# A change to a kernel

A Trainium2 kernel in raw Bass. Each change is traced through the code before it is run; then its result is given, and at the end why.

## The inputs

From the reference program:

~~~python
kernel_name = 'mk_dlrm_tower_d1_rec_r8_5cd529'
~~~

The reference program's inputs, by name, type and shape:

~~~text
r_dense_features: float32 [2048, 128]
ids: int32 [2048, 26]
tbl_0: float32 [12500, 128]
tbl_1: float32 [1250, 128]
tbl_2: float32 [1250, 128]
tbl_3: float32 [12500, 128]
tbl_4: float32 [125000, 128]
tbl_5: float32 [1250, 128]
tbl_6: float32 [1250, 128]
tbl_7: float32 [12500, 128]
tbl_8: float32 [12500, 128]
tbl_9: float32 [12500, 128]
tbl_10: float32 [1000, 128]
tbl_11: float32 [12500, 128]
tbl_12: float32 [12500, 128]
tbl_13: float32 [1000, 128]
tbl_14: float32 [1250, 128]
tbl_15: float32 [12500, 128]
tbl_16: float32 [1250, 128]
tbl_17: float32 [1000, 128]
tbl_18: float32 [1250, 128]
tbl_19: float32 [1000, 128]
tbl_20: float32 [1250, 128]
tbl_21: float32 [1000, 128]
tbl_22: float32 [1250, 128]
tbl_23: float32 [1000, 128]
tbl_24: float32 [1000, 128]
tbl_25: float32 [1250, 128]
W_top1: float32 [607, 512]
b_top1: float32 [512]
W_top2: float32 [512, 256]
b_top2: float32 [256]
W_top3: float32 [256, 1]
~~~

## The kernel

This version passes the check below.

~~~python
import numpy as np
import concourse.bass as bass
from concourse import mybir
from contextlib import ExitStack
F32 = mybir.dt.float32
F32R = mybir.dt.float32r
I32 = mybir.dt.int32
ALU = mybir.AluOpType
ACT = mybir.ActivationFunctionType
P = 128
D = 128
BATCH = 2048
TILES = BATCH // P
LAST = TILES - 1
JT = 2
BLOCKS = TILES // JT
BS = JT * P
N_TABLES = 26
SMALL = (10, 13, 17, 19, 21, 23, 24, 25)
SMALL_ROWS = (1000,) * 7 + (1250,)
LARGE = tuple(f for f in range(N_TABLES) if f not in SMALL)
CP = 125
CH = tuple(r // CP for r in SMALL_ROWS)
CH_AT = tuple(sum(CH[:k]) for k in range(len(CH)))
MAX_CH = max(CH)
NS, NG = len(SMALL), len(LARGE)
SLOTS = 1 + NS + NG
ORDER = (0,) + tuple(1 + f for f in SMALL) + tuple(1 + f for f in LARGE)
LOOKUPS = BLOCKS * NS
GS = 4
GROUPS = P // GS
BANK = 512
SEGS = 4
SEG_GROUPS = GROUPS // SEGS
BANK_GROUPS = 4
SEG_BANKS = SEG_GROUPS // BANK_GROUPS
W = P // GS
FT = P * W
OWN = (GS - 1) * W + SLOTS
FEAT_TILES = 4
TB = 4
CHUNK = tuple((g, min(TB, NG - g)) for g in range(0, NG, TB))
NC = len(CHUNK)
SLOTS_OF_ROWS = 6
TURNS_AT = ((0,), (1,), (2,), tuple(range(3, NC)))
PAIRS = SLOTS * (SLOTS - 1) // 2
DELTAS = PAIRS // SLOTS
XW = SLOTS + DELTAS
PC = 3
PR = PAIRS // PC
H1, H2 = 512, 256
N1, N2 = H1 // P, H2 // P
WHOLE_FIRST = (1, 3, 5, 7)
WANTED = 8
DENSE = 4
def lookup_at(t, s):
    u = SEGS * (t % 2) + s
    return (t // 2 + 1) * NS + u if u < NS and t // 2 + 1 < BLOCKS else None
def arrivals(q):
    return sum(16 * CHUNK[i % NC][1] for i in range(q % SLOTS_OF_ROWS, q + 1, SLOTS_OF_ROWS))
def tower_program(nc, gather_ids, small_ids, dense_cols, dense_rows, small_tables, large_tables,
                  w_pairs, w_dense, w_dense2, w2, w3, b1, b2, y):
    ctx = ExitStack()
    with ctx:
        def sb(name, shape, dt=F32):
            return ctx.enter_context(nc.sbuf_tensor(name, shape, dt))
        def sem(name):
            return ctx.enter_context(nc.semaphore(name))
        rows = sb("rows", [P, SLOTS_OF_ROWS, TB * D])
        feats = sb("feats", [P, FEAT_TILES * FT])
        onehot = [sb(f"onehot{i}", [CP, MAX_CH, BS], F32R) for i in range(2)]
        table_hi = sb("table_hi", [CP, sum(CH) * D], F32R)
        table_lo = sb("table_lo", [CP, sum(CH) * D], F32R)
        wanted = [sb(f"wanted{i}", [P, BS], I32) for i in range(WANTED)]
        row_no_i = sb("row_no_i", [CP, sum(sorted(set(CH)))], I32)
        row_no = sb("row_no", [CP, sum(sorted(set(CH)))])
        one = sb("one", [CP, 1])
        ids = sb("ids", [P, TILES, NG], I32)
        ident = sb("ident", [P, P])
        diag = [sb(f"diag{i}", [P, GROUPS * SLOTS]) for i in range(2)]
        table = sb("table", [P, W * XW])
        pairs = sb("pairs", [P, PAIRS])
        pairs_t = sb("pairs_t", [PR, PC * P])
        dense = [sb(f"dense{i}", [P, P]) for i in range(DENSE)]
        w1_sb = sb("w1_sb", [P, (PC + 1) * H1])
        w_add = sb("w_add", [P, H1])
        w2_sb = sb("w2_sb", [P, N1 * H2])
        w3_sb = sb("w3_sb", [P, N2])
        b1_sb = sb("b1_sb", [P, N1])
        b2_sb = sb("b2_sb", [P, N2])
        h1 = sb("h1", [P, N1 * P])
        h2 = sb("h2", [P, N2 * P])
        y_sb = sb("y_sb", [1, 2 * P])
        turn = [ctx.enter_context(nc.psum_tensor(f"turn{i}", [P, BANK], F32)) for i in range(2)]
        prod = [ctx.enter_context(nc.psum_tensor(f"prod{i}", [P, SEG_BANKS * BANK], F32)) for i in range(2)]
        look = ctx.enter_context(nc.psum_tensor("look", [P, BANK], F32))
        mlp = ctx.enter_context(nc.psum_tensor("mlp", [P, BANK], F32))
        ids_first_in = sem("ids_first_in")
        ids_rest_in = sem("ids_rest_in")
        gathered = [sem(f"gathered{i}") for i in range(SLOTS_OF_ROWS)]
        wanted_in = [sem(f"wanted_in{i}") for i in range(WANTED)]
        raw_in = [sem(f"raw_in{i}") for i in range(NS)]
        dense_in = [sem(f"dense_in{i}") for i in range(DENSE)]
        w_dense_in = sem("w_dense_in")
        w_in = sem("w_in")
        w1_ready = sem("w1_ready")
        ident_zero = sem("ident_zero")
        ident_ready = sem("ident_ready")
        row_no_made = sem("row_no_made")
        one_made = sem("one_made")
        diag_ready = sem("diag_ready")
        row_no_ready = sem("row_no_ready")
        pads_ready = sem("pads_ready")
        hi_ready = [sem(f"hi_ready{i}") for i in range(NS)]
        lo_ready = [sem(f"lo_ready{i}") for i in range(NS)]
        onehot_ready = sem("onehot_ready")
        look_full = sem("look_full")
        look_read = sem("look_read")
        turn_full = sem("turn_full")
        turn_read = sem("turn_read")
        dense_placed = sem("dense_placed")
        prod_full = sem("prod_full")
        prod_read = sem("prod_read")
        table_made = sem("table_made")
        table_wrapped = sem("table_wrapped")
        pairs_made = sem("pairs_made")
        pairs_turned = sem("pairs_turned")
        pairs_t_ready = sem("pairs_t_ready")
        l1_full = sem("l1_full")
        h1_ready = sem("h1_ready")
        l2_full = sem("l2_full")
        h2_ready = sem("h2_ready")
        l3_full = sem("l3_full")
        y_ready = sem("y_ready")
        y_stored = [sem(f"y_stored{i}") for i in range(2)]
        tail_l1_full = sem("tail_l1_full")
        tail_h1_ready = [sem(f"tail_h1_ready{i}") for i in range(2)]
        tail_l2_full = sem("tail_l2_full")
        tail_h2_ready = [sem(f"tail_h2_ready{i}") for i in range(2)]
        def slots_of(t):
            return feats[:, t % FEAT_TILES * FT:(t % FEAT_TILES + 1) * FT].rearrange("d (b w) -> d w b", w=W)
        def raw_table(k):
            if CH[k] == MAX_CH:
                return table[0:CP, 0:CH[k] * D]
            return feats[0:CP, 2 * FT + k * CH[k] * D:2 * FT + (k + 1) * CH[k] * D]
        def part_of(part, k):
            return part[:, CH_AT[k] * D:(CH_AT[k] + CH[k]) * D]
        def row_nos_at(h):
            return sum(x for x in set(CH) if x < h)
        def tail_bank(n):
            return prod[n // SEG_BANKS][:, (n % SEG_BANKS) * BANK:(n % SEG_BANKS) * BANK + P]
        def look_bank(v):
            return mlp if v < NS and v % 2 else look
        block = ctx.enter_context(nc.Block())
        @block.sync
        def _(sp):
            def load_wanted(v):
                if v >= WANTED:
                    sp.wait_ge(onehot_ready, v - WANTED + 1)
                sp.dma_start(wanted[v % WANTED][:, :],
                             small_ids[v // NS:v // NS + 1, v % NS, :].broadcast_to([P, BS]))\
                    .then_inc(wanted_in[v % WANTED], 16)
            def load_table(k):
                src = small_tables[k].rearrange("(p c) d -> p (c d)", c=CH[k])
                for a, b in ((0, 112), (112, CP)):
                    sp.dma_start(raw_table(k)[a:b, :], src[a:b, :]).then_inc(raw_in[k], 16)
            def load_dense(t):
                if t >= DENSE:
                    sp.wait_ge(l1_full, t - DENSE + 1)
                sp.dma_start(dense[t % DENSE][:, :], dense_rows[t]).then_inc(dense_in[t % DENSE], 16)
            def store_result(t):
                sp.wait_ge(y_ready, t + 1)
                sp.dma_start(y[t:t + 1, :], y_sb[:, (t % 2) * P:(t % 2 + 1) * P]).then_inc(y_stored[t % 2], 16)
            for k in range(NS):
                load_wanted(k)
                load_table(k)
                if k == 3:
                    load_dense(0)
            sp.dma_start(w1_sb[:, PC * H1:], w_dense).then_inc(w_dense_in, 16)
            sp.dma_start(w_add[:, :], w_dense2).then_inc(w_dense_in, 16)
            for v in range(NS, NS + WANTED - 1):
                load_wanted(v)
            load_dense(1)
            sp.dma_start(w1_sb[0:PR, 0:PC * H1].rearrange("p (c n) -> p c n", c=PC),
                         w_pairs.rearrange("c p n -> p c n")).then_inc(w_in, 16)
            sp.dma_start(w2_sb[:, :].rearrange("p (c n) -> p c n", c=N1),
                         w2.rearrange("(c p) n -> p c n", c=N1)).then_inc(w_in, 16)
            sp.dma_start(w3_sb[:, :], w3).then_inc(w_in, 16)
            sp.dma_start(b1_sb[:, :], b1).then_inc(w_in, 16)
            sp.dma_start(b2_sb[:, :], b2).then_inc(w_in, 16)
            for t in range(TILES):
                for s in range(SEGS):
                    v = lookup_at(t, s)
                    if v is not None and v + WANTED - 1 < LOOKUPS:
                        load_wanted(v + WANTED - 1)
                    if s == 1 and t + 2 < TILES:
                        load_dense(t + 2)
                    if s == 1 and t >= 2:
                        store_result(t - 2)
            store_result(TILES - 2)
            store_result(TILES - 1)
            for i in range(2):
                sp.wait_ge(y_stored[i], 16 * TILES // 2)
        @block.gpsimd
        def _(gp):
            for h in sorted(set(CH)):
                gp.iota(row_no_i[:, row_nos_at(h):row_nos_at(h) + h], pattern=[[1, h]], base=0, channel_multiplier=h)\
                    .then_inc(row_no_made, 1)
            gp.memset(ident[:, :], 0.0).then_inc(ident_zero, 1)
            gp.wait_ge(ident_zero, 1)
            gp.affine_select(out=ident[:, :], in_=ident[:, :], compare_op=ALU.not_equal, fill=1.0,
                             base=0, pattern=[[-1, P]], channel_multiplier=1).then_inc(ident_ready, 1)
            gp.wait_ge(ids_first_in, 16)
            for t in range(TILES):
                if t == 1:
                    gp.wait_ge(ids_rest_in, 16)
                for k, (g, m) in enumerate(CHUNK):
                    q = NC * t + k
                    if q >= SLOTS_OF_ROWS:
                        gp.wait_ge(turn_full, q - SLOTS_OF_ROWS + 1)
                    for f in range(m):
                        gp.indirect_dma_start(rows[:, q % SLOTS_OF_ROWS, f * D:(f + 1) * D], None, large_tables[g + f],
                                              bass.IndirectOffsetOnAxis(ap=ids[:, t, g + f:g + f + 1], axis=0))\
                            .then_inc(gathered[q % SLOTS_OF_ROWS], 16)
        @block.scalar
        def _(act):
            def round_table(k):
                act.wait_ge(raw_in[k], 32)
                nc.scalar.activation(part_of(table_hi, k), raw_table(k), ACT.Copy).then_inc(hi_ready[k], 1)
            def empty_lookup(v):
                act.wait_ge(look_full, v + 1)
                if v == NS:
                    act.wait_ge(pads_ready, FEAT_TILES)
                at = v // NS % 2 * JT * FT
                nc.scalar.activation(feats[:, at:at + JT * FT].rearrange("d (b w) -> d w b", w=W)[:, 1 + v % NS, :],
                                     look_bank(v)[:, 0:BS], ACT.Copy)\
                    .then_inc(look_read, 1)
            def empty_turn(t, k):
                q, (g, m) = NC * t + k, CHUNK[k]
                act.wait_ge(turn_full, q + 1)
                nc.scalar.activation(slots_of(t)[:, 1 + NS + g:1 + NS + g + m, :],
                                     turn[q % 2][:, 0:m * P].rearrange("d (f b) -> d f b", f=m), ACT.Copy)\
                    .then_inc(turn_read, 1)
            def place_dense(t):
                act.wait_ge(dense_in[t % DENSE], 16 * (t // DENSE + 1))
                nc.scalar.activation(slots_of(t)[:, 0, :].rearrange("d (n s) -> d n s", s=GS),
                                     dense[t % DENSE][:, :].rearrange("d (s n) -> d n s", s=GS), ACT.Copy)\
                    .then_inc(dense_placed, 1)
            def read_products(t, s):
                act.wait_ge(prod_full, SEGS * t + s + 1)
                if s == 0 and t >= 2:
                    act.wait_ge(table_made, t - 1)
                for i in range(GS):
                    last = nc.scalar.activation(
                        diag[t % 2][W * i:W * i + SLOTS, s * SEG_GROUPS * SLOTS:(s + 1) * SEG_GROUPS * SLOTS],
                        prod_part(prod[s % 2], i), ACT.Copy)
                last.then_inc(prod_read, 1)
            def copy_pairs(t, bank=mlp):
                act.wait_ge(pairs_turned, t + 1)
                nc.scalar.activation(pairs_t[:, :], bank[0:PR, 0:PC * P], ACT.Copy).then_inc(pairs_t_ready, 1)
            def copy_result(t):
                act.wait_ge(l3_full, t + 1)
                if t >= 2:
                    act.wait_ge(y_stored[t % 2], 16 * (t // 2))
                nc.scalar.activation(y_sb[:, (t % 2) * P:(t % 2 + 1) * P], mlp[0:1, 0:P], ACT.Copy).then_inc(y_ready, 1)
            act.dma_start(ids[:, 0, :], gather_ids[0]).then_inc(ids_first_in, 16)
            act.dma_start(ids[:, 1:, :], gather_ids[1:].rearrange("t p n -> p t n")).then_inc(ids_rest_in, 16)
            act.wait_ge(one_made, 1)
            nc.scalar.activation(y_sb[0:1, 0:1], one[0:1, :], ACT.Relu)
            round_table(0)
            round_table(2)
            empty_lookup(0)
            round_table(1)
            empty_lookup(1)
            round_table(4)
            empty_lookup(2)
            empty_turn(0, 0)
            round_table(3)
            empty_lookup(3)
            place_dense(0)
            round_table(6)
            empty_lookup(4)
            empty_turn(0, 1)
            round_table(5)
            empty_lookup(5)
            empty_turn(0, 2)
            empty_lookup(6)
            empty_turn(0, 3)
            round_table(7)
            empty_lookup(7)
            empty_turn(0, 4)
            act.wait_ge(diag_ready, 2)
            for t in range(LAST):
                for s in range(SEGS):
                    read_products(t, s)
                    if s == 0 and t >= 2:
                        copy_result(t - 2)
                    if t + 1 < TILES:
                        for k in TURNS_AT[s]:
                            empty_turn(t + 1, k)
                        if s == 1:
                            place_dense(t + 1)
                    if (v := lookup_at(t, s)) is not None:
                        empty_lookup(v)
                    if s == 1 and t >= 1:
                        copy_pairs(t - 1)
            read_products(LAST, 0)
            copy_result(LAST - 2)
            read_products(LAST, 1)
            copy_pairs(LAST - 1)
            read_products(LAST, 2)
            read_products(LAST, 3)
            act.wait_ge(l1_full, LAST)
            for n in range(N1):
                last = nc.scalar.activation(h1[:, n * P:(n + 1) * P], mlp[:, n * P:(n + 1) * P], ACT.Relu,
                                            bias=b1_sb[:, n:n + 1])
            last.then_inc(h1_ready, 1)
            copy_pairs(LAST, look)
            for n in range(0, N1, 2):
                act.wait_ge(tail_l1_full, n + 1)
                nc.scalar.activation(h1[:, n * P:(n + 1) * P], tail_bank(n), ACT.Relu, bias=b1_sb[:, n:n + 1])\
                    .then_inc(tail_h1_ready[0], 1)
            copy_result(LAST - 1)
            act.wait_ge(tail_l2_full, 1)
            nc.scalar.activation(h2[:, 0:P], turn[0][:, 0:P], ACT.Relu, bias=b2_sb[:, 0:1])\
                .then_inc(tail_h2_ready[0], 1)
            copy_result(LAST)
        @block.vector
        def _(dve):
            def one_hot(v):
                dve.wait_ge(wanted_in[v % WANTED], 16 * (v // WANTED + 1))
                if v >= 2:
                    dve.wait_ge(look_full, v - 1)
                h = CH[v % NS]
                for c in range(row_nos_at(h), row_nos_at(h) + h):
                    made = nc.vector.tensor_scalar(onehot[v % 2][:, c - row_nos_at(h), :], wanted[v % WANTED][0:CP, :],
                                                   row_no[:, c:c + 1], None, ALU.is_equal)
                made.then_inc(onehot_ready, 1)
            def second_part(k):
                dve.wait_ge(hi_ready[k], 1)
                nc.vector.tensor_tensor(part_of(table_lo, k), raw_table(k), part_of(table_hi, k).bitcast(F32),
                                        ALU.subtract).then_inc(lo_ready[k], 1)
            def make_table(t):
                dve.wait_ge(prod_read, SEGS * (t + 1))
                if t:
                    dve.wait_ge(pairs_made, t)
                by_row = table[:, :].rearrange("p (i x) -> p i x", x=XW)
                nc.vector.transpose(by_row[:, :, 0:SLOTS].rearrange("p i j -> p j i"),
                                    diag[t % 2][:, :].rearrange("p (n j) -> p j n", j=SLOTS)).then_inc(table_made, 1)
                dve.wait_ge(table_made, t + 1)
                wrapped = slice(SLOTS - DELTAS, SLOTS)
                nc.vector.tensor_copy(by_row[:, wrapped, SLOTS:XW], by_row[:, wrapped, 0:DELTAS])\
                    .then_inc(table_wrapped, 1)
                dve.wait_ge(table_wrapped, t + 1)
                if t:
                    dve.wait_ge(pairs_turned, t)
                after = bass.AP(tensor=table[:, :].tensor, offset=1, ap=[[W * XW, P], [XW + 1, SLOTS], [1, DELTAS]])
                nc.vector.tensor_copy(pairs[:, :].rearrange("p (i k) -> p i k", k=DELTAS), after)\
                    .then_inc(pairs_made, 1)
            def finish(out, bank, bias, n):
                return nc.vector.tensor_scalar(out[:, n * P:(n + 1) * P], bank, bias[:, n:n + 1], 0.0, ALU.add, ALU.max)
            def finish_first_layer(t):
                dve.wait_ge(l1_full, t + 1)
                for n in range(N1):
                    last = finish(h1, mlp[:, n * P:(n + 1) * P], b1_sb, n)
                last.then_inc(h1_ready, 1)
            def finish_second_layer(t):
                dve.wait_ge(l2_full, t + 1)
                for n in range(N2):
                    last = finish(h2, mlp[:, n * P:(n + 1) * P], b2_sb, n)
                last.then_inc(h2_ready, 1)
            for i in range(2):
                nc.vector.memset(slots_of(i)[:, SLOTS:W, :], 0.0).then_inc(pads_ready, 1)
            nc.vector.memset(one[:, :], 1.0).then_inc(one_made, 1)
            dve.wait_ge(row_no_made, len(set(CH)))
            nc.vector.tensor_copy(row_no[:, :], row_no_i[:, :]).then_inc(row_no_ready, 1)
            dve.wait_ge(row_no_ready, 1)
            for k in range(NS):
                one_hot(k)
                if k not in WHOLE_FIRST:
                    second_part(k)
            second_part(1)
            one_hot(NS)
            second_part(3)
            second_part(5)
            second_part(7)
            for k in range(NS):
                dve.wait_ge(lo_ready[k], 1)
            dve.wait_ge(look_full, NS)
            for i in range(2, FEAT_TILES):
                nc.vector.memset(slots_of(i)[:, SLOTS:W, :], 0.0).then_inc(pads_ready, 1)
            for i in range(2):
                nc.vector.memset(diag[i][:, :], 0.0).then_inc(diag_ready, 1)
            dve.wait_ge(w_dense_in, 32)
            nc.vector.tensor_tensor(w1_sb[:, PC * H1:], w1_sb[:, PC * H1:], w_add[:, :], ALU.add).then_inc(w1_ready, 1)
            for t in range(TILES):
                for s in range(SEGS):
                    v = lookup_at(t, s)
                    if v is not None and v + 1 < LOOKUPS:
                        one_hot(v + 1)
                    if s == 0 and t >= 1:
                        make_table(t - 1)
                        if t == 1:
                            dve.wait_ge(w_in, 5 * 16)
                    if s == 2 and 1 <= t < LAST:
                        finish_first_layer(t - 1)
                    if s == 3 and 1 <= t < LAST:
                        finish_second_layer(t - 1)
            make_table(LAST)
            finish_second_layer(LAST - 1)
            for n in range(1, N1, 2):
                dve.wait_ge(tail_l1_full, n + 1)
                finish(h1, tail_bank(n), b1_sb, n).then_inc(tail_h1_ready[1], 1)
            dve.wait_ge(tail_l2_full, 2)
            finish(h2, turn[1][:, 0:P], b2_sb, 1).then_inc(tail_h2_ready[1], 1)
        @block.tensor
        def _(pe):
            def look_up(v):
                k = v % NS
                if v == k and k in WHOLE_FIRST:
                    pe.wait_ge(raw_in[k], 32)
                elif v == k or v == NS + k and k in WHOLE_FIRST:
                    pe.wait_ge(hi_ready[k], 1)
                    pe.wait_ge(lo_ready[k], 1)
                pe.wait_ge(onehot_ready, v + 1)
                if v >= NS:
                    pe.wait_ge(look_read, v)
                elif v >= 2:
                    pe.wait_ge(look_read, v - 1)
                if v == k and k in WHOLE_FIRST:
                    for c in range(CH[k]):
                        last = nc.tensor.matmul(look_bank(v)[:, 0:BS], raw_table(k)[:, c * D:(c + 1) * D],
                                                onehot[v % 2][:, c, :].bitcast(F32), start=(c == 0), stop=(c == CH[k] - 1))
                else:
                    for c in range(CH[k]):
                        for part in (table_hi, table_lo):
                            last = nc.tensor.matmul(look_bank(v)[:, 0:BS], part_of(part, k)[:, c * D:(c + 1) * D],
                                                    onehot[v % 2][:, c, :], start=(c == 0 and part is table_hi),
                                                    stop=(c == CH[k] - 1 and part is table_lo))
                last.then_inc(look_full, 1)
            def turn_rows(t, k):
                q, (g, m) = NC * t + k, CHUNK[k]
                pe.wait_ge(gathered[q % SLOTS_OF_ROWS], arrivals(q))
                if q >= 2:
                    pe.wait_ge(turn_read, q - 1)
                for f in range(m):
                    last = nc.tensor.transpose(turn[q % 2][:, f * P:(f + 1) * P],
                                               rows[:, q % SLOTS_OF_ROWS, f * D:(f + 1) * D], ident[:, :])
                last.then_inc(turn_full, 1)
            def products(t, s):
                m = SEGS * t + s
                if m == 2 * SEGS:
                    pe.wait_ge(pads_ready, FEAT_TILES)
                if s == 0:
                    pe.wait_ge(turn_read, NC * (t + 1))
                    pe.wait_ge(look_read, NS * (t // 2 + 1))
                    pe.wait_ge(dense_placed, t + 1)
                if m >= 2:
                    pe.wait_ge(prod_read, m - 1)
                for g in range(SEG_GROUPS):
                    at = t % FEAT_TILES * FT + (s * SEG_GROUPS + g) * P
                    own = feats[:, at:at + OWN]
                    group = feats[:, at:at + P]
                    to = (g // BANK_GROUPS) * BANK + (g % BANK_GROUPS) * GS * SLOTS
                    last = nc.tensor.matmul(prod[s % 2][0:OWN, to:to + GS * SLOTS], own,
                                            group.rearrange("d (s w) -> d s w", w=W)[:, :, 0:SLOTS],
                                            start=True, stop=True)
                last.then_inc(prod_full, 1)
            def turn_pairs(t, bank=mlp):
                pe.wait_ge(pairs_made, t + 1)
                if t and bank is mlp:
                    pe.wait_ge(y_ready, t)
                for c in range(PC):
                    last = nc.tensor.transpose(bank[0:PR, c * P:(c + 1) * P], pairs[:, c * PR:(c + 1) * PR], ident[:, :])
                last.then_inc(pairs_turned, 1)
            def first_layer(t):
                pe.wait_ge(pairs_t_ready, t + 1)
                pe.wait_ge(dense_in[t % DENSE], 16 * (t // DENSE + 1))
                for n in range(N1):
                    for c in range(PC):
                        nc.tensor.matmul(mlp[:, n * P:(n + 1) * P], w1_sb[0:PR, c * H1 + n * P:c * H1 + (n + 1) * P],
                                         pairs_t[:, c * P:(c + 1) * P], start=(c == 0), stop=False)
                    last = nc.tensor.matmul(mlp[:, n * P:(n + 1) * P],
                                            w1_sb[:, PC * H1 + n * P:PC * H1 + (n + 1) * P],
                                            dense[t % DENSE][:, :], start=False, stop=True)
                last.then_inc(l1_full, 1)
            def second_layer(t):
                pe.wait_ge(h1_ready, t + 1)
                for n in range(N2):
                    for c in range(N1):
                        last = nc.tensor.matmul(mlp[:, n * P:(n + 1) * P],
                                                w2_sb[:, c * H2 + n * P:c * H2 + (n + 1) * P],
                                                h1[:, c * P:(c + 1) * P], start=(c == 0), stop=(c == N1 - 1))
                last.then_inc(l2_full, 1)
            def third_layer(t):
                pe.wait_ge(h2_ready, t + 1)
                for c in range(N2):
                    last = nc.tensor.matmul(mlp[0:1, 0:P], w3_sb[:, c:c + 1], h2[:, c * P:(c + 1) * P],
                                            start=(c == 0), stop=(c == N2 - 1))
                last.then_inc(l3_full, 1)
            pe.wait_ge(ident_ready, 1)
            pe.wait_ge(pads_ready, 2)
            for k in range(NS):
                look_up(k)
                if 1 <= k <= NC:
                    turn_rows(0, k - 1)
            for t in range(LAST):
                for s in range(SEGS):
                    products(t, s)
                    if s == 0 and t >= 2:
                        third_layer(t - 2)
                    if t + 1 < TILES:
                        for k in TURNS_AT[s]:
                            turn_rows(t + 1, k)
                    if (v := lookup_at(t, s)) is not None:
                        look_up(v)
                    if t == 1 and s == 1:
                        pe.wait_ge(w1_ready, 1)
                        pe.wait_ge(w_in, 5 * 16)
                    if s == 1 and t >= 1:
                        turn_pairs(t - 1)
                    if s == 2 and t >= 1:
                        first_layer(t - 1)
                    if s == 3 and t >= 1:
                        second_layer(t - 1)
            products(LAST, 0)
            third_layer(LAST - 2)
            products(LAST, 1)
            turn_pairs(LAST - 1)
            products(LAST, 2)
            products(LAST, 3)
            first_layer(LAST - 1)
            last_dense = dense[LAST % DENSE]
            pe.wait_ge(dense_in[LAST % DENSE], 16 * TILES // DENSE)
            pe.wait_ge(prod_read, SEGS * TILES)
            for n in range(N1):
                nc.tensor.matmul(tail_bank(n), w1_sb[:, PC * H1 + n * P:PC * H1 + (n + 1) * P], last_dense[:, :],
                                 start=True, stop=False)
            turn_pairs(LAST, look)
            second_layer(LAST - 1)
            pe.wait_ge(pairs_t_ready, TILES)
            for n in range(N1):
                for c in range(PC):
                    last = nc.tensor.matmul(tail_bank(n), w1_sb[0:PR, c * H1 + n * P:c * H1 + (n + 1) * P],
                                            pairs_t[:, c * P:(c + 1) * P], start=False, stop=(c == PC - 1))
                last.then_inc(tail_l1_full, 1)
            third_layer(LAST - 1)
            for n in range(N2):
                for c in range(N1):
                    pe.wait_ge(tail_h1_ready[c % 2], c // 2 + 1)
                    last = nc.tensor.matmul(turn[n][:, 0:P], w2_sb[:, c * H2 + n * P:c * H2 + (n + 1) * P],
                                            h1[:, c * P:(c + 1) * P], start=(c == 0), stop=(c == N1 - 1))
                last.then_inc(tail_l2_full, 1)
            pe.wait_ge(y_ready, LAST)
            for c in range(N2):
                pe.wait_ge(tail_h2_ready[c], 1)
                last = nc.tensor.matmul(mlp[0:1, 0:P], w3_sb[:, c:c + 1], h2[:, c * P:(c + 1) * P],
                                        start=(c == 0), stop=(c == N2 - 1))
            last.then_inc(l3_full, 1)
def prod_part(buf, i):
    return buf[W * i:W * i + SLOTS, :].rearrange("p (k r) -> p k r", k=SEG_BANKS)[:, :, 0:BANK_GROUPS * GS * SLOTS]\
        .rearrange("p k (g r) -> p k g r", g=BANK_GROUPS)[:, :, :, i * SLOTS:(i + 1) * SLOTS]
def kernel(**inputs):
    import concourse.bacc as bacc
    from concourse import mybir as _mybir
    from concourse.bass_utils import run_bass_kernel_spmd
    arr = {k: np.ascontiguousarray(v) for k, v in inputs.items()}
    ids, x, w1 = arr["ids"], arr["r_dense_features"], arr["W_top1"]
    by_column = ids.reshape(TILES, GS, GROUPS, N_TABLES).transpose(0, 2, 1, 3).reshape(TILES, P, N_TABLES)
    x_column = x.reshape(TILES, GS, GROUPS, D).transpose(0, 2, 1, 3).reshape(BLOCKS, BS, D)
    first = np.arange(SLOTS).repeat(DELTAS)
    second = (first + np.tile(np.arange(1, DELTAS + 1), SLOTS)) % SLOTS
    a, c = np.array(ORDER)[first], np.array(ORDER)[second]
    lo, hi = np.minimum(a, c), np.maximum(a, c)
    pair_row = D + lo * SLOTS - lo * (lo + 1) // 2 + hi - lo - 1
    feeds = {
        "gather_ids": by_column[:, :, list(LARGE)],
        "small_ids": by_column.reshape(BLOCKS, BS, N_TABLES)[:, :, list(SMALL)].transpose(0, 2, 1),
        "dense_cols": x_column.transpose(0, 2, 1),
        "dense_rows": x.reshape(TILES, P, D).transpose(0, 2, 1),
        **{f"tbl_{f}": arr[f"tbl_{f}"] for f in range(N_TABLES)},
        "w_pairs": w1[pair_row].reshape(PC, PR, H1),
        "w_dense": w1[:D],
        "w_dense2": w1[D + PAIRS:],
        "w2": arr["W_top2"],
        "w3": arr["W_top3"].reshape(N2, P).T,
        "b1": arr["b_top1"].reshape(N1, P).T,
        "b2": arr["b_top2"].reshape(N2, P).T,
    }
    feeds = {f"in_{k}": np.ascontiguousarray(v) for k, v in feeds.items()}
    nc = bacc.Bacc("TRN2", target_bir_lowering=False, num_devices=1)
    ap = {k: nc.dram_tensor(k, v.shape, _mybir.dt.from_np(v.dtype), kind="ExternalInput").ap()
          for k, v in feeds.items()}
    y = nc.dram_tensor("out_y", (TILES, P), F32, kind="ExternalOutput").ap()
    tower_program(nc, ap["in_gather_ids"], ap["in_small_ids"], ap["in_dense_cols"], ap["in_dense_rows"],
                  [ap[f"in_tbl_{f}"] for f in SMALL], [ap[f"in_tbl_{f}"] for f in LARGE],
                  ap["in_w_pairs"], ap["in_w_dense"], ap["in_w_dense2"], ap["in_w2"], ap["in_w3"],
                  ap["in_b1"], ap["in_b2"], y)
    r = run_bass_kernel_spmd(nc, [feeds], core_ids=[0])
    return r.results[0]["out_y"].reshape(BATCH, 1)
~~~

## The check

Each version is built for the chip and then run in the instruction-level simulator with its race detector on. The run must end, and the outputs must be finite and agree with the reference within bounds. A version can fail by a data race, a semaphore race, a deadlock, NaN or inf, wrong values, a read of memory that it has not written, or a refusal by the build. The simulator fills memory that was never written with NaN and refuses most reads of bytes that still belong to an earlier tile. The race detector takes semaphore waits and drains, with what follows from them, as order. Queue order serves between TensorE's matmuls and transposes, except in the row-tile case below; on another engine it does not order a compute instruction's write after an earlier compute instruction's read, whatever the distance. It also counts as data races, when nothing orders them, two engines on one PSUM bank and 32-partition quadrant, reads included; two matmuls from different row tiles of one tiling mode into one bank and quadrant; and two Pool instructions in which different Q7 cores both read or both write the same 16 partitions, the cores being counted from each operand's start partition. A wait on an engine's compute instruction covers its earlier compute instructions. Most reads of SBUF or PSUM bytes last written under another tensor's name are refused, padding included.

## Change 1, to the kernel above

~~~diff
--- before.py
+++ after.py
@@ -31,9 +31,9 @@
 GROUPS = P // GS
 BANK = 512
 SEGS = 4
-SEG_GROUPS = GROUPS // SEGS
 BANK_GROUPS = 4
-SEG_BANKS = SEG_GROUPS // BANK_GROUPS
+HALVES = GROUPS // BANK_GROUPS
+PRODS = 3
 W = P // GS
 FT = P * W
 OWN = (GS - 1) * W + SLOTS
@@ -92,8 +92,8 @@
         h2 = sb("h2", [P, N2 * P])
         y_sb = sb("y_sb", [1, 2 * P])
         turn = [ctx.enter_context(nc.psum_tensor(f"turn{i}", [P, BANK], F32)) for i in range(2)]
-        prod = [ctx.enter_context(nc.psum_tensor(f"prod{i}", [P, SEG_BANKS * BANK], F32)) for i in range(2)]
-        look = ctx.enter_context(nc.psum_tensor("look", [P, BANK], F32))
+        prod = [ctx.enter_context(nc.psum_tensor(f"prod{i}", [P, BANK], F32)) for i in range(PRODS)]
+        look = [ctx.enter_context(nc.psum_tensor(f"look{i}", [P, BANK], F32)) for i in range(2)]
         mlp = ctx.enter_context(nc.psum_tensor("mlp", [P, BANK], F32))
         ids_first_in = sem("ids_first_in")
         ids_rest_in = sem("ids_rest_in")
@@ -148,9 +148,7 @@
         def row_nos_at(h):
             return sum(x for x in set(CH) if x < h)
         def tail_bank(n):
-            return prod[n // SEG_BANKS][:, (n % SEG_BANKS) * BANK:(n % SEG_BANKS) * BANK + P]
-        def look_bank(v):
-            return mlp if v < NS and v % 2 else look
+            return (prod[n] if n < PRODS else look[1])[:, 0:P]
         block = ctx.enter_context(nc.Block())
         @block.sync
         def _(sp):
@@ -233,7 +231,7 @@
                     act.wait_ge(pads_ready, FEAT_TILES)
                 at = v // NS % 2 * JT * FT
                 nc.scalar.activation(feats[:, at:at + JT * FT].rearrange("d (b w) -> d w b", w=W)[:, 1 + v % NS, :],
-                                     look_bank(v)[:, 0:BS], ACT.Copy)\
+                                     look[v % 2][:, 0:BS], ACT.Copy)\
                     .then_inc(look_read, 1)
             def empty_turn(t, k):
                 q, (g, m) = NC * t + k, CHUNK[k]
@@ -246,14 +244,15 @@
                 nc.scalar.activation(slots_of(t)[:, 0, :].rearrange("d (n s) -> d n s", s=GS),
                                      dense[t % DENSE][:, :].rearrange("d (s n) -> d n s", s=GS), ACT.Copy)\
                     .then_inc(dense_placed, 1)
-            def read_products(t, s):
-                act.wait_ge(prod_full, SEGS * t + s + 1)
-                if s == 0 and t >= 2:
+            def read_products(t, h):
+                m = HALVES * t + h
+                act.wait_ge(prod_full, m + 1)
+                if h == 0 and t >= 2:
                     act.wait_ge(table_made, t - 1)
                 for i in range(GS):
                     last = nc.scalar.activation(
-                        diag[t % 2][W * i:W * i + SLOTS, s * SEG_GROUPS * SLOTS:(s + 1) * SEG_GROUPS * SLOTS],
-                        prod_part(prod[s % 2], i), ACT.Copy)
+                        diag[t % 2][W * i:W * i + SLOTS, h * BANK_GROUPS * SLOTS:(h + 1) * BANK_GROUPS * SLOTS],
+                        prod_part(prod[m % PRODS], i), ACT.Copy)
                 last.then_inc(prod_read, 1)
             def copy_pairs(t, bank=mlp):
                 act.wait_ge(pairs_turned, t + 1)
@@ -292,7 +291,8 @@
             act.wait_ge(diag_ready, 2)
             for t in range(LAST):
                 for s in range(SEGS):
-                    read_products(t, s)
+                    read_products(t, 2 * s)
+                    read_products(t, 2 * s + 1)
                     if s == 0 and t >= 2:
                         copy_result(t - 2)
                     if t + 1 < TILES:
@@ -305,17 +305,21 @@
                     if s == 1 and t >= 1:
                         copy_pairs(t - 1)
             read_products(LAST, 0)
+            read_products(LAST, 7)
             copy_result(LAST - 2)
-            read_products(LAST, 1)
+            read_products(LAST, 4)
+            read_products(LAST, 7)
             copy_pairs(LAST - 1)
-            read_products(LAST, 2)
-            read_products(LAST, 3)
+            read_products(LAST, 4)
+            read_products(LAST, 5)
+            read_products(LAST, 6)
+            read_products(LAST, 7)
             act.wait_ge(l1_full, LAST)
             for n in range(N1):
                 last = nc.scalar.activation(h1[:, n * P:(n + 1) * P], mlp[:, n * P:(n + 1) * P], ACT.Relu,
                                             bias=b1_sb[:, n:n + 1])
             last.then_inc(h1_ready, 1)
-            copy_pairs(LAST, look)
+            copy_pairs(LAST, look[0])
             for n in range(0, N1, 2):
                 act.wait_ge(tail_l1_full, n + 1)
                 nc.scalar.activation(h1[:, n * P:(n + 1) * P], tail_bank(n), ACT.Relu, bias=b1_sb[:, n:n + 1])\
@@ -341,7 +345,7 @@
                 nc.vector.tensor_tensor(part_of(table_lo, k), raw_table(k), part_of(table_hi, k).bitcast(F32),
                                         ALU.subtract).then_inc(lo_ready[k], 1)
             def make_table(t):
-                dve.wait_ge(prod_read, SEGS * (t + 1))
+                dve.wait_ge(prod_read, HALVES * (t + 1))
                 if t:
                     dve.wait_ge(pairs_made, t)
                 by_row = table[:, :].rearrange("p (i x) -> p i x", x=XW)
@@ -423,18 +427,16 @@
                     pe.wait_ge(hi_ready[k], 1)
                     pe.wait_ge(lo_ready[k], 1)
                 pe.wait_ge(onehot_ready, v + 1)
-                if v >= NS:
-                    pe.wait_ge(look_read, v)
-                elif v >= 2:
+                if v >= 2:
                     pe.wait_ge(look_read, v - 1)
                 if v == k and k in WHOLE_FIRST:
                     for c in range(CH[k]):
-                        last = nc.tensor.matmul(look_bank(v)[:, 0:BS], raw_table(k)[:, c * D:(c + 1) * D],
+                        last = nc.tensor.matmul(look[v % 2][:, 0:BS], raw_table(k)[:, c * D:(c + 1) * D],
                                                 onehot[v % 2][:, c, :].bitcast(F32), start=(c == 0), stop=(c == CH[k] - 1))
                 else:
                     for c in range(CH[k]):
                         for part in (table_hi, table_lo):
-                            last = nc.tensor.matmul(look_bank(v)[:, 0:BS], part_of(part, k)[:, c * D:(c + 1) * D],
+                            last = nc.tensor.matmul(look[v % 2][:, 0:BS], part_of(part, k)[:, c * D:(c + 1) * D],
                                                     onehot[v % 2][:, c, :], start=(c == 0 and part is table_hi),
                                                     stop=(c == CH[k] - 1 and part is table_lo))
                 last.then_inc(look_full, 1)
@@ -447,22 +449,22 @@
                     last = nc.tensor.transpose(turn[q % 2][:, f * P:(f + 1) * P],
                                                rows[:, q % SLOTS_OF_ROWS, f * D:(f + 1) * D], ident[:, :])
                 last.then_inc(turn_full, 1)
-            def products(t, s):
-                m = SEGS * t + s
-                if m == 2 * SEGS:
-                    pe.wait_ge(pads_ready, FEAT_TILES)
-                if s == 0:
+            def products(t, h):
+                m = HALVES * t + h
+                if h == 0:
+                    if t == 2:
+                        pe.wait_ge(pads_ready, FEAT_TILES)
                     pe.wait_ge(turn_read, NC * (t + 1))
                     pe.wait_ge(look_read, NS * (t // 2 + 1))
                     pe.wait_ge(dense_placed, t + 1)
-                if m >= 2:
-                    pe.wait_ge(prod_read, m - 1)
-                for g in range(SEG_GROUPS):
-                    at = t % FEAT_TILES * FT + (s * SEG_GROUPS + g) * P
+                if m >= PRODS:
+                    pe.wait_ge(prod_read, m - PRODS + 1)
+                for g in range(BANK_GROUPS):
+                    at = t % FEAT_TILES * FT + (h * BANK_GROUPS + g) * P
                     own = feats[:, at:at + OWN]
                     group = feats[:, at:at + P]
-                    to = (g // BANK_GROUPS) * BANK + (g % BANK_GROUPS) * GS * SLOTS
-                    last = nc.tensor.matmul(prod[s % 2][0:OWN, to:to + GS * SLOTS], own,
+                    to = g * GS * SLOTS
+                    last = nc.tensor.matmul(prod[m % PRODS][0:OWN, to:to + GS * SLOTS], own,
                                             group.rearrange("d (s w) -> d s w", w=W)[:, :, 0:SLOTS],
                                             start=True, stop=True)
                 last.then_inc(prod_full, 1)
@@ -506,7 +508,8 @@
                     turn_rows(0, k - 1)
             for t in range(LAST):
                 for s in range(SEGS):
-                    products(t, s)
+                    products(t, 2 * s)
+                    products(t, 2 * s + 1)
                     if s == 0 and t >= 2:
                         third_layer(t - 2)
                     if t + 1 < TILES:
@@ -524,19 +527,23 @@
                     if s == 3 and t >= 1:
                         second_layer(t - 1)
             products(LAST, 0)
+            products(LAST, 7)
             third_layer(LAST - 2)
-            products(LAST, 1)
+            products(LAST, 4)
+            products(LAST, 7)
             turn_pairs(LAST - 1)
-            products(LAST, 2)
-            products(LAST, 3)
+            products(LAST, 4)
+            products(LAST, 5)
+            products(LAST, 6)
+            products(LAST, 7)
             first_layer(LAST - 1)
             last_dense = dense[LAST % DENSE]
             pe.wait_ge(dense_in[LAST % DENSE], 16 * TILES // DENSE)
-            pe.wait_ge(prod_read, SEGS * TILES)
+            pe.wait_ge(prod_read, HALVES * TILES)
             for n in range(N1):
                 nc.tensor.matmul(tail_bank(n), w1_sb[:, PC * H1 + n * P:PC * H1 + (n + 1) * P], last_dense[:, :],
                                  start=True, stop=False)
-            turn_pairs(LAST, look)
+            turn_pairs(LAST, look[0])
             second_layer(LAST - 1)
             pe.wait_ge(pairs_t_ready, TILES)
             for n in range(N1):
@@ -558,8 +565,8 @@
                                         start=(c == 0), stop=(c == N2 - 1))
             last.then_inc(l3_full, 1)
 def prod_part(buf, i):
-    return buf[W * i:W * i + SLOTS, :].rearrange("p (k r) -> p k r", k=SEG_BANKS)[:, :, 0:BANK_GROUPS * GS * SLOTS]\
-        .rearrange("p k (g r) -> p k g r", g=BANK_GROUPS)[:, :, :, i * SLOTS:(i + 1) * SLOTS]
+    return buf[W * i:W * i + SLOTS, 0:BANK_GROUPS * GS * SLOTS]\
+        .rearrange("p (g r) -> p g r", g=BANK_GROUPS)[:, :, i * SLOTS:(i + 1) * SLOTS]
 def kernel(**inputs):
     import concourse.bacc as bacc
     from concourse import mybir as _mybir
~~~

### Trace

1. Hunks in the diff's order.
- Constants: `SEG_GROUPS` and `SEG_BANKS` go; `HALVES = GROUPS // BANK_GROUPS` = 32 // 4 = 8 and `PRODS = 3` come.
- PSUM: `prod` becomes three one-bank tensors (was two of two banks); `look` becomes two one-bank tensors.
- `tail_bank(n)`: `prod[0..2]`, then `look[1]`; `look_bank` goes, so `mlp` no longer serves lookups.
- `empty_lookup`: reads `look[v % 2]`.
- ACT `read_products(t, h)`: now per half, m = 8t+h, waits `prod_full` m+1, bank `prod[m % 3]`.
- ACT main loop: two reads per segment.
- ACT tail: halves 0, 7, 4, 7, 4, 5, 6, 7; `copy_pairs(LAST, look[0])`.
- `make_table`: waits `prod_read` 8(t+1).
- `look_up`: one rule, `look_read` v-1 for v >= 2; writes `look[v % 2]`.
- PE `products(t, h)`: four groups per half, waits `prod_read` m-2 for m >= 3.
- PE main loop: two products per segment.
- PE tail: halves 0, 7, 4, 7, 4, 5, 6, 7; `prod_read` 128; `turn_pairs(LAST, look[0])`.
- `prod_part`: view of one bank.

2. PSUM space. `turn` 2 + `prod` 3 + `look` 2 + `mlp` 1 = 8 banks of 2 KiB. The Trainium skill gives eight banks per partition, so the allocation fits exactly. One half uses 4 groups × 4 × 27 = 432 columns of 512, inside one bank, and the output's 123 partitions start at 0.

3. Does `prod_part` name written columns only? The PE writes `to = g * GS * SLOTS` = 0, 108, 216, 324, each 108 wide, so 0..431. The reader takes `0:BANK_GROUPS * GS * SLOTS` = 0:432, split as g=4, r=108, with `i * SLOTS:(i + 1) * SLOTS`. For i=3 that is 81:108 on partitions 96..122. The result has 4 × 27 = 108 elements per partition; `diag` gets `h*108:(h+1)*108`, also 108. Over h = 0..7 this covers 864 = 32 × 27. Shapes agree, and the reads stay in written bytes.

4. Lookup banks. Is `look[v % 2]` read before it is overwritten? Its earlier user is v-2, whose read is increment number v-1 of `look_read`, and `pe.wait_ge(look_read, v - 1)` asks for that. At v=8 the wait is 7, covering v=6. Reads of `look_full` v+1 by ACT are in order with that. No PE write meets a reader in the same bank.

The removed stronger wait at v >= 8 was `look_read` v. Did it guard anything else? `empty_lookup(16)` overwrites feature tile 0, and it waits `look_full` 17, whose matmuls follow all of the products of tiles 0 and 1 on the PE; matmuls complete in program order by the Trainium skill. The raw tables in `feats` are guarded by `pads_ready` at v = 8, and the DVE memsets come after `look_full` 8. So the ordering stands without the removed wait.

5. Early trips of the products. t=0, s=0: m=0 and m=1 run with no bank wait, into `prod[0]` and `prod[1]`. s=1: m=2 into `prod[2]`; m=3 waits `prod_read` 1, the read of m=0, the last user of `prod[0]`. ACT reads m=0, m=1 before its turn and lookup work at s=0, so the increment arrives. A middle trip: t=5, h=3, m=43, waits `prod_read` 41, which is the read of m=40, in bank 1; 43 % 3 = 1. The bank is right.

At h=0, t=2 the pads wait is kept inside the `h == 0` branch, m=16. It is the same place as the old m=8.

6. `diag` reuse. Half 0 waits `table_made` t-1, meaning the table for t-2 has been made; `make_table(t-2)` runs on the DVE at trip t-1 after `prod_read` 8(t-1). ACT needs it only at trip t, and it has issued all 8(t-1) reads by then. No cycle there.

7. Main loop's end: t runs 0..14, eight products and eight reads each, so `prod_full` and `prod_read` can both reach 120.

8. Tail, PE side. `products(LAST, 0)`: m = 8·15 + 0 = 120; wait `prod_read` 118; satisfied. Increment to `prod_full` 121. Next `products(LAST, 7)`: m = 127; `pe.wait_ge(prod_read, m - PRODS + 1)` asks for `prod_read` >= 125.

9. Tail, ACT side. `read_products(LAST, 0)` waits `prod_full` 121, which is met, and `table_made` 14, made in the DVE's trip t=14 for tile 13; `prod_read` becomes 121. Next `read_products(LAST, 7)` waits `act.wait_ge(prod_full, m + 1)` = 128.

Can anything else raise either count? `prod_read` is incremented only by `last.then_inc(prod_read, 1)` in `read_products`, and `prod_full` only by `last.then_inc(prod_full, 1)` in `products`. The PE stands at 125 with `prod_read` at 121; ACT stands at 128 with `prod_full` at 121. Neither queue can pass its wait, since both are in the engine's own program before the next increment. This holds on every schedule.

The other engines follow: the DVE waits in `make_table(LAST)` on `prod_read` 128, and SP waits on `y_ready` for `store_result(13)`, since `copy_result(13)` sits behind ACT's stuck read.

10. Further matters in that tail: the calls 0, 7, 4, 7, 4, 5, 6, 7 number eight, but halves 1, 2 and 3 are never computed for the last tile, and `prod[m % PRODS]` would be walked out of turn. Were the waits to pass, `diag[1]` would keep tile 13's values in halves 1..3, which would give wrong values. That point is never reached.

11. The remaining tail banks. `tail_bank(3)` is `look[1]`; its last reader is lookup 63, and `products(14, 0)` waits `look_read` 64. `look[0]` for `turn_pairs(LAST, look[0])` is covered likewise. `mlp` now starts with `turn_pairs(0)`. None of these gives an earlier fault.

12. Weighing. Steps 2 to 7 show no race, missing write or space fault before the last tile. Step 8 against step 9 is certain: PE needs 125 with 121 available, while ACT needs 128 with 121 available. The wrong values of step 10 lie behind it. The forecast is a deadlock in the last tile.

Verdict before the run: it deadlocks (chance of passing: 2 in 100).

### Result

The version deadlocked.

~~~text
DeadlockException: Deadlock detected!
simulate(): machine quiescent with 44 timeline(s) still parked — deadlock:
  core 0 I-2235: parked on SemWait { wait: SyncWait { sync_type: semaphore, id: 160, ant_name: Some("prod_full"), wait_mode: sem_ge_imm, wait_value: Some(128), wait_reg: None }, receive_overhead_ns: 8 }
  core 0 I-250: parked on SemWait { wait: SyncWait { sync_type: semaphore, id: 172, ant_name: Some("y_ready"), wait_mode: sem_ge_imm, wait_value: Some(14), wait_reg: None }, receive_overhead_ns: 0 }
  core 0 I-3218: parked on SemWait { wait: SyncWait { sync_type: semaphore, id: 161, ant_name: Some("prod_read"), wait_mode: sem_ge_imm, wait_value: Some(128), wait_reg: None }, receive_overhead_ns: 11 }
  core 0 I-5992: parked on SemWait { wait: SyncWait { sync_type: semaphore, id: 161, ant_name: Some("prod_read"), wait_mode: sem_ge_imm, wait_value: Some(125), wait_reg: None }, receive_overhead_ns: 29 }
[cut]
~~~

## Trying a fix

Steps 8 and 9 found it: `prod_read` 125 is the PE's wait and `prod_full` 128 is ACT's, each for half 7 called second. Step 9 also explains `prod_read` 128 and `y_ready` 14. Both tails must call halves 0 to 7 in order.

~~~diff
--- before.py
+++ after.py
@@ -306,8 +306,8 @@
                         copy_pairs(t - 1)
             read_products(LAST, 0)
-            read_products(LAST, 7)
+            read_products(LAST, 1)
             copy_result(LAST - 2)
-            read_products(LAST, 4)
-            read_products(LAST, 7)
+            read_products(LAST, 2)
+            read_products(LAST, 3)
             copy_pairs(LAST - 1)
             read_products(LAST, 4)
@@ -528,8 +528,8 @@
                         second_layer(t - 1)
             products(LAST, 0)
-            products(LAST, 7)
+            products(LAST, 1)
             third_layer(LAST - 2)
-            products(LAST, 4)
-            products(LAST, 7)
+            products(LAST, 2)
+            products(LAST, 3)
             turn_pairs(LAST - 1)
             products(LAST, 4)
~~~

In order, m runs 120 to 127 and the PE waits ask for `prod_read` 118 to 125, each the read of m-3. ACT's waits ask for `prod_full` 121 to 128, so both counts reach 128, and all of `diag[1]` is rewritten. The remaining risk is a fault in the code after the deadlock, chiefly the tail banks; their last readers are covered by `prod_read` 128 and `look_read` 64. A pass is very likely. Chance of passing: 95 in 100.

The patched version passed the check.

The run confirms that with both hunks in place the check passes, so the tail banks and everything after the deadlock hold in the simulator; the patched version was not run on a chip. The patch cures the fault and gives up no part of the change: three product banks, two lookup banks and the halves all stay. Neither hunk was run alone. The code shows no other place to mend.

## Why change 1 failed

Each wait takes its count from the half index, in `products` and in `read_products`, while the counts rise by one per call. Before the change both tails named segments 0 to 3 once each, in order, so index and count agreed. By the code, either hunk alone would still hang (not run). A chip would hang too (not run): the Trainium skill's page on debugging hangs names unsatisfiable semaphore waits as a cause.

The trace in hindsight. The forecast was right, and steps 8 and 9 decided it; both hold. The message prints the wanted values, and the reached value of 121 follows from the code.

Step 10's second fault, halves 1, 2 and 3 never computed for the last tile, is real in the code but was never reached. The patched version does not have it, because both lists now name every half once. The doubts closed in steps 2 to 7 and 11 lie in lines that the patched version keeps, so its pass agrees with them in the simulator: the eight-bank fit, the reuse of `look[v % 2]` under `look_read` v-1, and the three-bank turn of `prod`.

To carry over. When a loop is re-cut into finer pieces whose waits derive counts from the piece index, list the indices that each unrolled tail passes on both engines. Where they do not run consecutively, recount each wait against the calls made before it: a skipped index can ask for increments that no call makes in time, and a repeated or lower index can ask for too few.
